# A change to a kernel

A Trainium2 kernel in raw Bass. Each change is traced through the code before it is run; then its result is given, and at the end why.

## The inputs

From the reference program:

~~~python
kernel_name = 'mk_macaron_d1_jaxref_r8_82bf64'
_drawn_inputs = setup_inputs
def setup_inputs(seed: int=0):
    np.random.seed(seed)
    _w = jnp.asarray
    def _L0_attn_setup():
        import jax, jax.numpy as jnp
        import numpy as np
        GAMMA = 0.96875
        H = 128
        B = 4
        L = 256
        key = jax.random.key(seed)
        k0, k1, k2, k3, k4 = jax.random.split(key, 5)
        x = jax.random.normal(k0, (B, L, H), dtype=jnp.float32)
        weight_q = jax.random.normal(k1, (H, H), dtype=jnp.float32) / H
        weight_k = jax.random.normal(k2, (H, H), dtype=jnp.float32) / H
        weight_v = jax.random.normal(k3, (H, H), dtype=jnp.float32) / H
        theta = jax.random.normal(k4, (H,), dtype=jnp.float32) / H
        return {'x': x, 'weight_q': weight_q, 'weight_k': weight_k, 'weight_v': weight_v, 'theta': theta}
    _L0_attn_in = _L0_attn_setup()
    def _L0_ffn_setup():
        import jax, jax.numpy as jnp
        import numpy as np
        B, S, D, H, E, F, K = (2, 128, 128, 16, 8, 512, 2)
        EPS = 1e-05
        def _layernorm(x, g, b):
            mu = jnp.mean(x, axis=-1, keepdims=True)
            var = jnp.mean(jnp.square(x - mu), axis=-1, keepdims=True)
            return (x - mu) * jax.lax.rsqrt(var + EPS) * g + b
        key = jax.random.key(seed)
        ks = jax.random.split(key, 12)
        w = lambda k, shape: jax.random.normal(k, shape, dtype=jnp.float32) * 0.02
        return {'x': jax.random.normal(ks[0], (B, S, D), dtype=jnp.float32), 'ln1_g': jnp.ones((D,), jnp.float32), 'ln1_b': jnp.zeros((D,), jnp.float32), 'ln2_g': jnp.ones((D,), jnp.float32), 'ln2_b': jnp.zeros((D,), jnp.float32), 'Wq': w(ks[1], (D, D)), 'Wk': w(ks[2], (D, D)), 'Wv': w(ks[3], (D, D)), 'Wo': w(ks[4], (D, D)), 'Wg': w(ks[5], (D, E)), 'W1': w(ks[6], (E, D, F)), 'b1': jnp.zeros((E, F), jnp.float32), 'W2': w(ks[7], (E, F, D)), 'b2': jnp.zeros((E, D), jnp.float32)}
    _L0_ffn_in = _L0_ffn_setup()
    _d = {'L0_attn_x': _L0_attn_in['x'], 'L0_attn_weight_q': _L0_attn_in['weight_q'], 'L0_attn_weight_k': _L0_attn_in['weight_k'], 'L0_attn_weight_v': _L0_attn_in['weight_v'], 'L0_attn_theta': _L0_attn_in['theta'], 'L0_ffn_ln1_g': _L0_ffn_in['ln1_g'], 'L0_ffn_ln1_b': _L0_ffn_in['ln1_b'], 'L0_ffn_ln2_g': _L0_ffn_in['ln2_g'], 'L0_ffn_ln2_b': _L0_ffn_in['ln2_b'], 'L0_ffn_Wq': _L0_ffn_in['Wq'], 'L0_ffn_Wk': _L0_ffn_in['Wk'], 'L0_ffn_Wv': _L0_ffn_in['Wv'], 'L0_ffn_Wo': _L0_ffn_in['Wo'], 'L0_ffn_Wg': _L0_ffn_in['Wg'], 'L0_ffn_W1': _L0_ffn_in['W1'], 'L0_ffn_b1': _L0_ffn_in['b1'], 'L0_ffn_W2': _L0_ffn_in['W2'], 'L0_ffn_b2': _L0_ffn_in['b2']}
    _x0 = _d['L0_attn_x']
    _d['L0_attn_x'] = jax.random.normal(jax.random.fold_in(jax.random.key(seed), 1), (4, 1024, 128), dtype=_x0.dtype)
    del _x0
    return _d
def setup_inputs(seed=0):
    import zlib
    import numpy as np
    out = dict(_drawn_inputs(seed))
    spreads = {'L0_ffn_ln1_g': (1.0, 0.6),
     'L0_ffn_ln1_b': (0.0, 0.8),
     'L0_ffn_ln2_g': (1.0, 0.6),
     'L0_ffn_ln2_b': (0.0, 0.737),
     'L0_ffn_b1': (0.0, 0.799),
     'L0_ffn_b2': (0.0, 0.444)}
    factors = {'L0_ffn_Wq': 8.0, 'L0_ffn_Wk': 8.0, 'L0_ffn_Wv': 8.0, 'L0_ffn_Wo': 8.0, 'L0_ffn_W1': 3.011}
    for name, (base, spread) in spreads.items():
        noise = np.random.default_rng([zlib.crc32(name.encode()), seed]).standard_normal(out[name].shape)
        drawn = base * np.exp(spread * noise) if base else spread * noise
        out[name] = jnp.asarray(drawn.astype(out[name].dtype))
    for name, factor in factors.items():
        out[name] = (out[name] * factor).astype(out[name].dtype)
    return out
~~~

## The kernel

This version passes the check below. Parts that the changes do not touch are left out, as marked.

~~~python
from contextlib import ExitStack
import concourse.bass as bass
from concourse import mybir
ALU = mybir.AluOpType
ACT = mybir.ActivationFunctionType
F32 = mybir.dt.float32
I32 = mybir.dt.int32
BF16 = mybir.dt.bfloat16
AX = mybir.AxisListType
P = 128
D = 128
BATCH, SEQ = 4, 1024
TOK = BATCH * SEQ
TILES = TOK // P
CHUNKS = TILES // 4
HEADS, DH = 16, 8
GH = 4
GROUPS = BATCH * HEADS // GH
PAIRS = GH // 2
KT = SEQ // P
ROWS = 64
EXPERTS, FF = 8, 512
FB = FF // P
BLOCKS = EXPERTS * FB
X_LOADS = 4
SLOTS = 256
MOE_TILES = (2 * TOK + EXPERTS * (SLOTS - 1)) // SLOTS
EARLY = -(-(2 * (TOK - SEQ) - EXPERTS * (SLOTS - 1)) // SLOTS)
REST = MOE_TILES - EARLY
REGION = TOK
ROOM = EXPERTS * REGION + MOE_TILES * SLOTS
WIDE = D + 2
AT_PLACE, AT_WEIGHT = D, D + 1
CLEARS = 52
CLEAR = ROOM * WIDE // P // CLEARS
W_B1, W_B2, W_ROW = 2 * FF, 2 * FF + FB, 2 * FF + FB + D
NWT = 5
NY = 8
EPS = 1e-5
SCALE = float(DH) ** -0.5
GAMMA = 0.96875
Q_PARTS = (0, 0, 1, 1, 0, 2)
K_PARTS = (0, 1, 0, 1, 2, 0)
MAX_ROW = 8 * len(Q_PARTS)
SCORE_ROWS = MAX_ROW + 3
C_IDENT, C_MASK, C_ROW, C_COL, C_RANK = 0, 128, 256, 384, 385
C_EARLIER = C_RANK + EXPERTS
C_BASE = C_EARLIER + P
C_STEPS = C_BASE + EXPERTS
C_FULL = C_STEPS + REGION // SLOTS
C_UPTO = C_FULL + REGION // SLOTS
C_TILE = C_UPTO + EXPERTS * EXPERTS
C_FIRST = C_TILE + MOE_TILES
C_DEST = C_FIRST + MOE_TILES
C_SPARE = C_DEST + 2 * KT
C_END = C_SPARE + 2 * MOE_TILES
SMALL = (("table", C_END), ("cols", 8), ("wqkv", 3 * D), ("wo", D), ("wg", EXPERTS), ("rw", 4 * D))
RING = (0, 1, 7)
PV_BANK = 6
LOADS = 2 * 2 * len(Q_PARTS)
def asides(g):
    jobs = {}
    def put(s, *job):
        jobs.setdefault(s, []).append(job)
    b, gi = mixed_batch(g), g % 4
    if b is not None and gi < 2:
        put(0, "cx", 2 * b + gi)
        put(2, "wo", 2 * b + gi)
    if g >= 0:
        put(3, "nm", g, 1)
    if g + 1 < GROUPS:
        put(12, "nm", g + 1, 0)
    if b is not None and gi < 2:
        put(13, "zt", 2 * b + gi)
        put(15, "lg", 2 * b + gi)
    if b is not None and gi == 2:
        put(13, "pre", b)
    if g == GROUPS - 1:
        put(1, "cnt")
        put(14, "cx", CHUNKS - 2)
    if g == -1:
        for c in (2, 3):
            for what in ("turn", "k", "q", "v"):
                put(0, what, c)
        for c in (4, 5, 6, 7):
            for n, what in enumerate(("turn", "k", "q", "v")):
                if 4 * c - 15 + n < 16:
                    put(4 * c - 15 + n, what, c)
    if g == 0:
        put(1, "v", CHUNKS - 1)
    return jobs
def mixed_batch(g):
    return g // 4 - 1 if g >= 4 else None
LAST = CHUNKS - 1
LATE = (("wo", LAST - 1), ("cx", LAST), ("wo", LAST), ("zt", LAST - 1), ("lg", LAST - 1), ("zt", LAST),
        ("lg", LAST), ("pre", BATCH - 1), ("cnt",))
LATE_AT = {0: LATE[2:3], 1: LATE[3:4], 2: LATE[4:5], 3: LATE[5:6], 4: LATE[6:7], 7: LATE[7:9]}
def late(layer, job):
    return layer * len(LATE) + LATE.index(job)
def score_slots():
    order = []
    for layer in range(2):
# ... lines 103 to 115 left out
    for layer in range(2):
# ... lines 117 to 126 left out
S_SLOT = score_slots()
M_SLOT = max_slots()
S_LAST = [S_SLOT[layer, "s", GROUPS - 1, 15, 3] + 1 for layer in range(2)]
M_LAST = [M_SLOT[layer, "ctx", GROUPS - 1, 1] + 1 for layer in range(2)]
def s_bank(i):
    return RING[i % len(RING)]
def m_bank(i):
    return 2 + 2 * (i % 2)
class Chain:
    def __init__(self, eng, sem, apart=None):
        self.eng, self.sem, self.n, self.base, self.apart = eng, sem, 0, 0, apart
    def link(self, ins):
        self.mark(ins)
        self.need()
    def mark(self, ins):
        self.n += 1
        ins.then_inc(self.sem, 1)
    def need(self):
        self.eng.wait_ge(self.sem, self.base + self.n)
        if self.apart and not isinstance(self.base, int):
            self.apart()
    def loop(self, i, per):
        self.start = self.n
        self.base = i * per
    def end(self, times, per):
        assert self.n == self.start + per, (self.n - self.start, per)
        self.n = self.start + times * per
        self.base = 0
def macaron(nc, x_in, small_in, w, out):
    with ExitStack() as ctx:
        def sb(name, shape, dt=F32):
            return ctx.enter_context(nc.sbuf_tensor(name, shape, dt))
        def sem(name):
            return ctx.enter_context(nc.semaphore(name))
# ... lines 161 to 164 left out
        at = dict(zip([name for name, _ in SMALL], [sum(w for _, w in SMALL[:i]) for i in range(len(SMALL))]))
        part = {name: small[:, at[name]:at[name] + w] for name, w in SMALL}
        wqkv_sb, wo_sb, wg_sb, rw_sb, tab = (part[n] for n in ("wqkv", "wo", "wg", "rw", "table"))
        cols = part["cols"]
        ident_b = sb("ident_b", [P, P], BF16)
        st = sb("st", [P, TILES * 6])
# ... lines 171 to 189 left out
        before = sb("before", [P, KT, EXPERTS])
# ... lines 191 to 201 left out
        with ExitStack() as phase:
            def at_(name, shape, dt=F32):
                return phase.enter_context(nc.sbuf_tensor(name, shape, dt))
# ... lines 205 to 207 left out
            vst = [at_(f"vst{i}", [P, KT, GH, 32]) for i in range(2)]
            ct = at_("ct", [P, 512])
            ah = [at_(f"ah{i}", [P, 512])[:, :] for i in range(2)]
            nmax = at_("nmax", [P, 2, 2, 16])
# ... lines 212 to 216 left out
        with ExitStack() as phase:
            def at_(name, shape, dt=F32):
                return phase.enter_context(nc.sbuf_tensor(name, shape, dt))
# ... lines 220 to 223 left out
        with ExitStack() as phase:
            def at_(name, shape, dt=F32):
                return phase.enter_context(nc.sbuf_tensor(name, shape, dt))[:, :]
# ... lines 227 to 240 left out
        rows_dram = nc.dram_tensor("rows_scratch", [ROOM, WIDE], F32, kind="Internal").ap()
        y_dram = nc.dram_tensor("y_scratch", [1 + 2 * 2 * TOK + MOE_TILES * SLOTS, D], F32, kind="Internal").ap()
        part_dram = nc.dram_tensor("part_scratch", [2, BATCH, 2, 3, P, SEQ], BF16, kind="Internal").ap()
        nm_dram = nc.dram_tensor("nm_scratch", [2, 48, P], BF16, kind="Internal").ap()
        ps = ctx.enter_context(nc.psum_tensor("ps", [P, 8, 512], F32))
# ... lines 246 to 255 left out
        max_filled, max_taken = sem("max_filled"), sem("max_taken")
        pv_done, ct_ready = sem("pv_done"), sem("ct_ready")
        split_done = [sem("k_split"), sem("q_split")]
        part_written = sem("part_written")
# ... lines 260 to 287 left out
        def parts(eng, chain, room, a, half):
            dst = [part_sb[a][:, i, half * 512:half * 512 + 512] for i in range(3)]
            chain.link(eng.tensor_copy(dst[0], raw[a]))
            chain.link(eng.tensor_tensor(room, raw[a], dst[0], ALU.subtract))
            chain.link(eng.tensor_copy(dst[1], room))
            return eng.tensor_tensor(dst[2], room, dst[1], ALU.subtract)
        @block.sync
        def _(sp):
            width = TILES * D // X_LOADS
            for i in range(X_LOADS):
                cut = slice(i * width, (i + 1) * width)
                sp.dma_start(x[:, cut], x_in[:, cut]).then_inc(x_loaded[i], 16)
            sp.dma_start(small[:, :], small_in).then_inc(small_loaded, 16)
            def write_parts(layer, c):
                b, half = c // 2, c % 2
                for a in range(2):
                    sp.wait_ge(split_done[a], layer * CHUNKS + c + 1)
                    sp.dma_start(part_dram[layer, b, a].rearrange("i p n -> p i n")[:, :, half * 512:half * 512 + 512],
                                 part_sb[a][:, :, half * 512:half * 512 + 512]).then_inc(part_written, 16)
            def load_stacks(layer, g):
# ... lines 308 to 313 left out
                for a, stack, order in ((0, ks[G % 3], K_PARTS), (1, qs[G % 3], Q_PARTS)):
                    for hb in range(2):
                        for j, part in enumerate(order):
                            src = part_dram[layer, b, a, part, gi * 32:gi * 32 + 32, :].rearrange(
                                "(r h d) n -> h d r n", r=PAIRS, h=2)
                            row = ROWS * hb + 8 * j
                            sp.dma_start(stack[row:row + 8, :, :], src[hb]).then_inc(stack_loaded[G % 3], 16)
            def stack_max(layer, g, half):
                G = layer * GROUPS + g
# ... lines 323 to 332 left out
            def attend(layer):
                write_parts(layer, 0)
                write_parts(layer, 1)
                load_stacks(layer, 0)
                for g in range(-1, GROUPS):
                    if g + 2 < GROUPS:
                        load_stacks(layer, g + 2)
                    if g >= 0:
                        stack_max(layer, g, 1)
                    if g < 0:
                        for c in range(2, 6):
                            write_parts(layer, c)
                    if g + 1 < GROUPS:
                        stack_max(layer, g + 1, 0)
                    if g < 0:
                        for c in range(6, CHUNKS):
                            write_parts(layer, c)
                    if layer == 0 and g < 7:
                        clear_rows(range(CLEARS * (g + 1) // 8, CLEARS * (g + 2) // 8))
            def clear_rows(pieces):
                if pieces[0] == 0:
                    sp.wait_ge(stacks_clear, 1)
                for i in pieces:
                    sp.dma_start(rows_dram.rearrange("(p a) d -> p (a d)", p=P)[:, i * CLEAR:(i + 1) * CLEAR],
                                 wt[0][:, 0:CLEAR]).then_inc(rows_clear, 16)
# ... lines 358 to 360 left out
                def row_of(i):
                    return sp.value_load(listed[0:1, 1, i:i + 1], min_val=0, max_val=ROOM - SLOTS)
# ... lines 363 to 378 left out
                def load_sums(o):
                    for k in range(2):
                        at = 1 + (2 * layer + k) * TOK
                        sp.dma_start(y_sb[:, k, 2 * o:2 * o + 2, :].rearrange("p c n -> p (c n)"),
                                     y_dram[at:at + TOK, :].rearrange("(p r) d -> p (r d)", p=P)[
                                         :, o * 1024:(o + 1) * 1024]).then_inc(y_loaded[o], 16)
# ... lines 385 to 401 left out
        def _(pool):
            def apart():
                pool.nop(nofuse=True)
# ... lines 405 to 424 left out
            def split_max(layer, g, half):
                G = layer * GROUPS + g
# ... lines 427 to 436 left out
            def split_chunk(layer, c):
                for a, name in ((0, "k"), (1, "q")):
                    pool.wait_ge(s_taken, S_SLOT[layer, name, c] + 1)
                    pool.wait_ge(part_written, 32 * (layer * CHUNKS + c // 2 * 2))
                    parts(pool, chain, left, a, c % 2).then_inc(split_done[a], 1)
# ... lines 442 to 453 left out
            def norm2(layer, c):
# ... lines 455 to 464 left out
                pool.wait_ge(zn2_ready, n + 1)
                some = slice(c % 2 * 4, c % 2 * 4 + 4)
                pool.tensor_copy(zn2[:, b % 2, 1, some, 0:D], zn2[:, b % 2, 0, some, 0:D])
                pool.tensor_scalar(zn2[:, b % 2, :, some, AT_PLACE],
# ... lines 469 to 487 left out
                def wide(j):
                    return gs[:, j, :].unsqueeze(2).broadcast_to([P, KT, EXPERTS])
# ... lines 490 to 522 left out
            def root(layer, c):
                n = layer * CHUNKS + c
                pool.wait_ge(ln_ready, n + 1)
                pool.wait_ge(zn2_ready, n)
                chain.link(pool.tensor_scalar(var2[:, :], mv2[:, :, 1], EPS, None, ALU.add))
                pool.tensor_tensor(rs2[:, :], var2[:, :], inverse_root[:, :], ALU.pow).then_inc(root_ready, 1)
# ... lines 529 to 547 left out
            def attend(layer):
                constant_parts()
                pool.wait_ge(norm_ready, 2 * layer + 1)
                pool.memset(carry[:, :], 0.0)
                for g in range(-1, GROUPS):
                    b, gi = mixed_batch(g), g % 4
                    if g >= 0:
                        split_max(layer, g, 1)
                    if g + 1 < GROUPS:
                        values(layer, g + 1)
                    if b is not None and gi < 2:
                        residual(layer, 2 * b + gi)
                    if b is not None and gi == 2:
                        for i in range(4):
                            work(layer, b, i)
                    if b is not None and gi == 3:
                        work(layer, b, 6)
                        work(layer, b, 7)
                        scatter(layer, b, range(0, KT // 2))
                    if g < 0:
                        for c in range(2, 6):
                            split_chunk(layer, c)
                    if g + 1 < GROUPS:
                        split_max(layer, g + 1, 0)
                    if g < 0:
                        for c in range(6, CHUNKS):
                            split_chunk(layer, c)
                    if b is not None and gi < 2:
                        norm2(layer, 2 * b + gi)
                    if b is not None and gi == 2:
                        work(layer, b, 4)
                        work(layer, b, 5)
                        add_before(layer, b)
                    if b is not None and gi == 3:
                        scatter(layer, b, range(KT // 2, KT))
            def retain():
                def one(c, u):
                    pool.wait_ge(rq_ready, c + 1)
                    pool.tensor_tensor(rqd[u].rearrange("p (b t) -> p b t", b=BATCH),
                                       rq[u].rearrange("p (b t) -> p b t", b=BATCH),
                                       tab[:, C_ROW:C_ROW + P].unsqueeze(1).broadcast_to([P, BATCH, P]),
                                       ALU.mult).then_inc(rqd_ready, 1)
                with pool.Fori(0, KT // 2) as i:
                    one(i * 2, 0)
                    one(i * 2 + 1, 1)
                pool.wait_ge(rx_done, KT)
            pool.memset(state[:, :], 0.0)
            pool.memset(ones[:, :], 1.0)
            pool.memset(wt[0][:, :], 0.0)
            chain.link(pool.memset(inverse_root[:, :], -0.5))
            pool.wait_ge(small_loaded, 16)
            for layer in range(2):
                attend(layer)
                send(layer)
                if layer == 0:
                    retain()
        @block.scalar
        def _(act):
            def std(n):
                act.wait_ge(var_ready, n)
                act.activation(sd[:, :], ta[:, :], ACT.Sqrt).then_inc(sd_ready, 1)
            def normed(layer, c):
                if c >= 2:
                    act.wait_ge(s_filled, S_SLOT[layer, "turn", c - 2] + 1)
                for j in range(4):
                    t = c * 4 + j
                    last = act.activation(az[c % 2][:, j * D:(j + 1) * D], x[:, t * D:(t + 1) * D], ACT.Identity,
                                          scale=rstd2[:, t:t + 1], bias=shift[:, t:t + 1])
                last.then_inc(az_ready, 1)
            def aside(layer, job):
                i = S_SLOT[(layer,) + job]
                act.wait_ge(s_filled, i + 1)
                bank = ps[:, s_bank(i), :]
                what = job[0]
                if what == "turn":
                    act.activation(ah[job[1] % 2], bank, ACT.Identity, scale=cols[:, 0:1],
                                   bias=cols[:, 1:2]).then_inc(s_taken, 1)
                    if 2 <= job[1] < CHUNKS - 2:
                        normed(layer, job[1] + 2)
                elif what in ("k", "q"):
                    a, c = "kq".index(what), job[1]
                    if layer or c:
                        act.wait_ge(split_done[a], layer * CHUNKS + c)
                    act.activation(raw[a], bank, ACT.Copy).then_inc(s_taken, 1)
                elif what == "v":
                    b, half = job[1] // 2, job[1] % 2
                    act.activation(values_of[b][:, 4 * half:4 * half + 4, :],
                                   bank.rearrange("p (t n) -> p t n", t=4), ACT.Copy).then_inc(s_taken, 1)
                elif what == "cx":
                    act.activation(cxt[job[1] % 2], bank, ACT.Copy).then_inc(s_taken, 1)
                elif what == "wo":
                    if layer or job[1]:
                        act.wait_ge(x_halved, layer * CHUNKS + job[1])
                    act.activation(wo_out, bank, ACT.Copy).then_inc(s_taken, 1)
                elif what == "zt":
                    act.activation(mtf[job[1] % 2], bank, ACT.Identity, scale=cols[:, 2:3], bias=cols[:, 3:4]).then_inc(s_taken, 1)
                elif what == "lg":
                    b, half = job[1] // 2, job[1] % 2
                    if layer * BATCH + b:
                        act.wait_ge(lm_ready, layer * BATCH + b)
                    act.activation(gate[:, 0, 4 * half:4 * half + 4, :],
                                   bank[:, 0:4 * EXPERTS].rearrange("p (t e) -> p t e", t=4),
                                   ACT.Copy).then_inc(s_taken, 1)
                elif what == "pre":
                    act.activation(pos[:, :, :], bank[:, 0:KT * EXPERTS].rearrange("p (t e) -> p t e", t=KT),
                                   ACT.Copy).then_inc(s_taken, 1)
                elif what == "cnt":
                    act.activation(counts[:, :], bank[:, 0:EXPERTS], ACT.Copy).then_inc(s_taken, 1)
                else:
                    g, half = job[1:]
                    G = layer * GROUPS + g
                    if G:
                        act.wait_ge(nm_written, 16 * (2 * G + half - 1))
                    act.activation(nmt[0:48, half, :], bank.bitcast(BF16)[0:48, 0:P], ACT.Copy).then_inc(s_taken, 1)
            def project(layer):
                std(3 * layer + 1)
                std(3 * layer + 2)
                act.wait_ge(norm_ready, 2 * layer + 1)
                for c in range(2):
                    normed(layer, c)
                for c in range(2):
                    aside(layer, ("turn", c))
                for c in range(2):
                    for what in ("k", "q", "v"):
                        aside(layer, (what, c))
                for c in (2, 3):
                    normed(layer, c)
            def keep_context(layer, g, half):
                G = layer * GROUPS + g
                act.wait_ge(pv_done, 16 * G + 8 * half + 8)
                act.activation(ct[:, :], ps[:, PV_BANK, :], ACT.Copy).then_inc(ct_ready, 1)
            def attend(layer):
                for g in range(-1, GROUPS):
                    G, jobs = layer * GROUPS + g, asides(g)
                    for s in range(16):
                        if s == 2 and g >= 1:
                            keep_context(layer, g - 1, 1)
                        if s == 10 and g >= 0:
                            keep_context(layer, g, 0)
                        if s == 2 and g % 4 == 2 and mixed_batch(g) is not None:
                            expo(layer, mixed_batch(g))
                        for u in range(GH):
                            if u == 2:
                                for job in jobs.get(s, ()):
                                    aside(layer, job)
                            if g < 0:
                                continue
                            i = S_SLOT[layer, "s", g, s, u]
                            act.wait_ge(s_filled, i + 1)
                            step = G * 16 + s
                            if u == 0 and step >= 3:
                                act.wait_ge(pv_done, step - 2)
                            act.activation(pbuf[:, step % 3, u, :], ps[:, s_bank(i), :], ACT.Exp,
                                           scale=SCALE).then_inc(s_taken, 1)
                keep_context(layer, GROUPS - 1, 1)
            def late_aside(layer, job):
                i = late(layer, job)
                act.wait_ge(late_filled, i + 1)
                bank = ps[:, i % 2, :]
                what = job[0]
                if what == "cx":
                    ins = act.activation(cxt[job[1] % 2], bank, ACT.Copy)
                elif what == "zt":
                    ins = act.activation(mtf[job[1] % 2], bank, ACT.Identity, scale=cols[:, 2:3], bias=cols[:, 3:4])
                elif what == "lg":
                    half = job[1] % 2
                    act.wait_ge(lm_ready, layer * BATCH + BATCH - 1)
                    ins = act.activation(gate[:, 0, 4 * half:4 * half + 4, :],
                                         bank[:, 0:4 * EXPERTS].rearrange("p (t e) -> p t e", t=4), ACT.Copy)
                elif what == "pre":
                    ins = act.activation(pos[:, :, :], bank[:, 0:KT * EXPERTS].rearrange("p (t e) -> p t e", t=KT),
                                         ACT.Copy)
                else:
                    ins = act.activation(counts[:, :], bank[:, 0:EXPERTS], ACT.Copy)
                ins.then_inc(late_taken[i % 2], 1)
            def copy_rows(layer, c):
                b, some = BATCH - 1, slice(c % 2 * 4, c % 2 * 4 + 4)
                act.wait_ge(zn2_ready, layer * CHUNKS + c + 1)
                act.activation(zn2[:, b % 2, 1, some, 0:D], zn2[:, b % 2, 0, some, 0:D], ACT.Copy).then_inc(copied, 1)
            def expo(layer, b):
                act.wait_ge(lm_ready, layer * BATCH + b + 1)
                act.activation(gate[:, 2, :, :], gate[:, 1, :, :], ACT.Exp).then_inc(ex_ready, 1)
            def mix(layer):
                late_aside(layer, ("cx", LAST))
                for i in range(MOE_TILES):
                    if i == 6:
                        expo(layer, BATCH - 1)
                    n = layer * MOE_TILES + i
                    act.wait_ge(wt_loaded[n % NWT], 16 * (n // NWT + 1))
                    if n >= 2:
                        act.wait_ge(y_filled, n - 1)
                    for f in range(FB):
                        if f % 2 == 0:
                            act.wait_ge(h_filled, 2 * n + f // 2 + 1)
                        act.activation(mh[n % 2][:, f, :], ps[:, 2 + 2 * (n % 2) + f // 2, f % 2 * SLOTS:f % 2 * SLOTS + SLOTS],
                                       ACT.Gelu_apprx_tanh, bias=wt[n % NWT][:, W_B1 + f:W_B1 + f + 1]
                                       ).then_inc(gelu_done, 1)
                    for job in LATE_AT.get(i, ()):
                        if job[0] != "wo":
                            late_aside(layer, job)
                    if i in (1, 3):
                        copy_rows(layer, LAST - 1 if i == 1 else LAST)
            def retain():
                act.wait_ge(theta_z, 1)
                act.activation(cols[:, 6:7], cols[:, 5:6], ACT.Exp).then_inc(theta_e, 1)
                std(3)
                act.wait_ge(norm_ready, 2)
                act.wait_ge(theta_e, 2)
                def normed_x(c, u, first):
                    if not first:
                        act.wait_ge(rz_turned, c - 1)
                    for b in range(BATCH):
                        t = c + b * KT
                        last = act.activation(zn[u][:, b * D:(b + 1) * D], x[:, bass.ds(t * D, D)], ACT.Identity,
                                              scale=rstd[:, bass.ds(t, 1)], bias=shift[:, bass.ds(t, 1)])
                    last.then_inc(rz_ready, 1)
                def operands(c, u, first):
                    if not first:
                        act.wait_ge(ro_done, c - 1)
                    act.wait_ge(rq_done, c + 1)
                    act.activation(rq[u], ps[:, 0, :], ACT.Copy, scale=cols[:, 7:8]).then_inc(rq_ready, 1)
                    act.wait_ge(rk_done, c + 1)
                    act.activation(rk[u], ps[:, 1, :], ACT.Copy).then_inc(rk_ready, 1)
                    act.wait_ge(rkv_done, c + 1)
                    act.activation(rkd[u].rearrange("p (b d) -> p b d", b=BATCH),
                                   ps[:, 2:4, :].rearrange("p a (b n) -> p (a b) n", b=2)[:, :, D:2 * D],
                                   ACT.Copy, scale=tab[:, C_COL:C_COL + 1]).then_inc(rkd_ready, 1)
                normed_x(0, 0, True)
                normed_x(1, 1, True)
                operands(0, 0, True)
                normed_x(2, 0, False)
                operands(1, 1, True)
                normed_x(3, 1, False)
                with act.Fori(1, KT // 2 - 1) as i:
                    for u in range(2):
                        operands(i * 2 + u, u, False)
                        normed_x(i * 2 + (u + 2), u, False)
                operands(KT - 2, 0, False)
                operands(KT - 1, 1, False)
            act.wait_ge(small_loaded, 16)
            for layer in range(2):
                project(layer)
                attend(layer)
                mix(layer)
                if layer == 0:
                    retain()
        @block.vector
        def _(dve):
            chain = Chain(dve, dve_seq)
            def tile_stats(t):
                dve.bn_stats(st[:, bass.ds(t * 6, 6)], x[:, bass.ds(t * D, D)]).then_inc(stats_done, 1)
# ... lines 799 to 810 left out
            def project(layer):
# ... lines 812 to 830 left out
                for c in range(2):
                    for a, name in ((0, "k"), (1, "q")):
                        dve.wait_ge(s_taken, S_SLOT[layer, name, c] + 1)
                        parts(dve, chain, ct[:, :], a, c).then_inc(split_done[a], 1)
            def context(layer, g, half):
                i = M_SLOT[layer, "ctx", g, half]
# ... lines 837 to 845 left out
            def top(layer, g, s, u):
                i = M_SLOT[layer, "m", g, s, u]
                half, kh, j = s // 8, s % 8 // 4, s % 4
                if g and s % 8 == 0 and u == 0:
                    dve.wait_ge(neg_ready, 2 * (layer * GROUPS + g) - 1 + half)
                dve.wait_ge(max_filled, i + 1)
                bank = m_bank(i)
                dve.tensor_reduce(nmax[:, half, kh, 4 * j + 2 * u:4 * j + 2 * u + 2], ps[:, bank:bank + 2, :],
                                  AX.X, ALU.max, negate=True).then_inc(max_taken, 1)
            def both_halves(layer, g, half):
                dve.wait_ge(max_taken, M_SLOT[layer, "m", g, 8 * half + 7, 1] + 1)
                if layer * GROUPS + g:
                    dve.wait_ge(nm_ready, 2 * (layer * GROUPS + g) - 1 + half)
                dve.tensor_tensor(negm[:, half, :], nmax[:, half, 0, :], nmax[:, half, 1, :],
                                  ALU.min).then_inc(neg_ready, 1)
            def attend(layer):
                for g in range(-1, GROUPS):
                    for s in range(16):
                        if g + 1 < GROUPS:
                            top(layer, g + 1, s, 0)
                        if s == 0 and g >= 0:
                            both_halves(layer, g, 1)
                        if s == 8 and g + 1 < GROUPS:
                            both_halves(layer, g + 1, 0)
                        if g + 1 < GROUPS:
                            top(layer, g + 1, s, 1)
                        if s == 4 and g >= 1:
                            context(layer, g - 1, 1)
                        if s == 12 and g >= 0:
                            context(layer, g, 0)
                        mix_early(layer, g, s)
# ... lines 877 to 947 left out
            def wide(i):
                return gs[:, i, :].unsqueeze(2).broadcast_to([P, KT, EXPERTS])
            def ln2_stats(layer, c):
                dve.wait_ge(x2_ready, layer * (CHUNKS - 2) + c + 1)
                for j in range(4):
                    last = dve.bn_stats(st2[:, j, :], x2[:, j * D:(j + 1) * D])
                chain.mark(last)
            def ln2_mean(layer, c):
                chain.need()
                if layer or c:
                    dve.wait_ge(zn2_ready, layer * CHUNKS + c)
                for j in range(4):
                    last = dve.bn_aggr(mv2[:, j, :], st2[:, j, :])
                last.then_inc(ln_ready, 1)
            REDUCE_AT = {0: 0, 3: 1, 4: 2, 5: 3, 7: 4, 10: 5, 12: 6}
# ... lines 963 to 1082 left out
            GATE_STEPS = 27
# ... lines 1084 to 1090 left out
            def tiles_of(first_step, compare):
                chain.link(dve.tensor_tensor(over, counts[0:1, :].unsqueeze(2).broadcast_to([1, e, per]),
                                             tab[0:1, first_step:first_step + per].unsqueeze(1)
                                             .broadcast_to([1, e, per]), compare))
                chain.link(dve.tensor_reduce(n_of, over, AX.X, ALU.add))
            def running(n):
                chain.link(dve.tensor_tensor(part_n, upto, n.unsqueeze(1).broadcast_to([1, e, e]), ALU.mult))
                chain.link(dve.tensor_reduce(ends, part_n, AX.X, ALU.add))
# ... lines 1099 to 1125 left out
            def list_counts(layer):
                j = late(layer, ("cnt",))
                dve.wait_ge(late_taken[j % 2], j // 2 + 1)
                tiles_of(C_STEPS, ALU.is_gt)
                dve.tensor_tensor(ahead[:, 0:e - 1], n_of[:, 0:e - 1], used[:, 1:e], ALU.subtract)
                chain.link(dve.tensor_tensor(to_do, n_of, used, ALU.subtract))
                running(to_do)
            def list_rest(layer):
                expert, row = expert_rows(REST, ahead)
                chain.link(dve.scalar_tensor_tensor(out=row, in0=used[:, 0:1].broadcast_to([1, REST]),
                                                    scalar=float(SLOTS), in1=row, op0=ALU.mult, op1=ALU.add))
                dve.tensor_copy(listed[:, 0, EARLY:MOE_TILES], expert)
                dve.tensor_copy(listed[:, 1, EARLY:MOE_TILES], row).then_inc(list_ready, 1)
            def mix(layer):
                first = layer * MOE_TILES
                def take_turned(i):
                    n = first + i
                    dve.wait_ge(mx_turned, n + 1)
                    if n >= 2:
                        dve.wait_ge(h_filled, 2 * n - 2)
                    dve.tensor_scalar(mx[n % 2][:, :], ps[:, 2 + 2 * (n % 2), 0:SLOTS], cols[:, 2:3], cols[:, 3:4],
                                      ALU.mult, ALU.add).then_inc(mx_ready, 1)
# ... lines 1148 to 1200 left out
                def turned_z(c, u):
                    dve.wait_ge(rz_turned, c + 1)
                    dve.tensor_copy(rzt[u], ps[:, 7, :]).then_inc(rzt_ready, 1)
                def values(c, u):
                    dve.wait_ge(rkd_ready, c + 1)
                    dve.tensor_copy(rv[u].rearrange(b4, b=BATCH),
                                    ps[:, 2:4, :].rearrange("p a (b n) -> p (a b) n", b=2)[:, :, 0:D]
                                    ).then_inc(rv_ready, 1)
                def result(c):
                    dve.wait_ge(ro_done, c + 1)
                    xs = x[:, :].rearrange(b4, b=BATCH)[:, :, bass.ds(c * D, D)]
                    dve.tensor_tensor(xs, ps[:, 5, :].rearrange(b4, b=BATCH), xs, ALU.add).then_inc(rx_done, 1)
                def result_stats(c):
                    dve.wait_ge(rx_done, c + 1)
                    dve.nop(nofuse=True)
                    for b in range(BATCH):
                        tile_stats(c + b * KT)
# ... lines 1218 to 1249 left out
                    retain()
        @block.tensor
        def _(pe):
            mm = pe.matmul
            def turn4(bank, src):
                for j in range(4):
                    last = pe.transpose(ps[:, bank, j * P:(j + 1) * P], src[:, j * P:(j + 1) * P], ident)
                return last
            def s_slot(*key):
                i = S_SLOT[key]
                if i >= len(RING):
                    pe.wait_ge(s_taken, i + 1 - len(RING))
                return s_bank(i)
            def m_slot(*key):
                i = M_SLOT[key]
                if i >= 2:
                    pe.wait_ge(max_taken, i - 1)
                return m_bank(i)
            def aside(layer, job):
                what = job[0]
                if what == "turn":
                    c = job[1]
                    pe.wait_ge(az_ready, layer * CHUNKS + c + 1)
                    bank = s_slot(layer, *job)
                    turn4(bank, az[c % 2]).then_inc(s_filled, 1)
                elif what in ("k", "q"):
                    c, first = job[1], D * "qk".index(what)
                    pe.wait_ge(s_taken, S_SLOT[layer, "turn", c] + 1)
                    bank = s_slot(layer, *job)
                    mm(ps[:, bank, :], wqkv_sb[:, first:first + D], ah[c % 2], start=True,
                       stop=True).then_inc(s_filled, 1)
                elif what == "v":
                    c = job[1]
                    bank = s_slot(layer, *job)
                    for j in range(4):
                        last = mm(ps[:, bank, j * D:(j + 1) * D], ah[c % 2][:, j * P:(j + 1) * P],
                                  wqkv_sb[:, 2 * D:3 * D], start=True, stop=True)
                    last.then_inc(s_filled, 1)
                elif what == "cx":
                    c = job[1]
                    pe.wait_ge(max_taken, M_SLOT[layer, "ctx", 4 * (c // 2) + 3, c % 2] + 1)
                    bank = s_slot(layer, *job)
                    turn4(bank, cx[:, c * 512:(c + 1) * 512]).then_inc(s_filled, 1)
                elif what == "wo":
                    pe.wait_ge(s_taken, S_SLOT[layer, "cx", job[1]] + 1)
                    bank = s_slot(layer, *job)
                    for j in range(4):
                        last = mm(ps[:, bank, j * P:(j + 1) * P], cxt[job[1] % 2][:, j * P:(j + 1) * P], wo_sb[:, :],
                                  start=True, stop=True)
                    last.then_inc(s_filled, 1)
                elif what == "zt":
                    c = job[1]
                    pe.wait_ge(zn2_ready, layer * CHUNKS + c + 1)
                    bank = s_slot(layer, *job)
                    for j in range(4):
                        last = pe.transpose(ps[:, bank, j * P:(j + 1) * P], zn2[:, c // 2 % 2, 0, c % 2 * 4 + j, 0:D], ident)
                    last.then_inc(s_filled, 1)
                elif what == "lg":
                    pe.wait_ge(s_taken, S_SLOT[layer, "zt", job[1]] + 1)
                    bank = s_slot(layer, *job)
                    for j in range(4):
                        last = mm(ps[:, bank, j * EXPERTS:(j + 1) * EXPERTS], mtf[job[1] % 2][:, j * P:(j + 1) * P], wg_sb[:, :],
                                  start=True, stop=True)
                    last.then_inc(s_filled, 1)
                elif what == "pre":
                    pe.wait_ge(before_ready, layer * BATCH + job[1] + 1)
                    bank = s_slot(layer, *job)
                    to = ps[:, bank, 0:KT * EXPERTS]
                    mm(to, tab[:, C_EARLIER:C_EARLIER + P], gate[:, 8].rearrange("p t e -> p (t e)"), start=True,
                       stop=False)
                    mm(to, ones[:, :], before[:, :, :].rearrange("p t e -> p (t e)"), start=False,
                       stop=True).then_inc(s_filled, 1)
                elif what == "cnt":
                    pe.wait_ge(before_ready, layer * BATCH + BATCH - 1)
                    bank = s_slot(layer, *job)
                    mm(ps[:, bank, 0:EXPERTS], ones[:, :], carry[:, :], start=True, stop=True).then_inc(s_filled, 1)
                else:
                    g, half = job[1:]
                    pe.wait_ge(nm_ready, 2 * (layer * GROUPS + g) + half + 1)
                    bank = s_slot(layer, *job)
                    pe.transpose(ps[:, bank, :].bitcast(BF16)[:, 0:P], nm[:, half, :],
                                 ident_b[:, :]).then_inc(s_filled, 1)
            def project(layer):
                for c in range(2):
                    aside(layer, ("turn", c))
                for c in range(2):
                    for what in ("k", "q", "v"):
                        aside(layer, (what, c))
            def score(layer, g, s, u):
                G = layer * GROUPS + g
                if s % 8 == 0 and u == 0:
                    pe.wait_ge(nm_stacked[s // 8], 32 * (G + 1))
                bank = s_slot(layer, "s", g, s, u)
                rows = slice(u % 2 * ROWS, u % 2 * ROWS + SCORE_ROWS)
                mm(ps[:, bank, :], ks[G % 3][rows, u // 2, s % 8 * P:(s % 8 + 1) * P],
                   qs[G % 3][rows, u // 2, s // 8 * 512:s // 8 * 512 + 512], start=True,
                   stop=True).then_inc(s_filled, 1)
            def top(layer, g, s, pair):
                G = layer * GROUPS + g
                half, kh, j = s // 8, s % 8 // 4, s % 4
                if s == 0 and pair == 0:
                    pe.wait_ge(stack_loaded[G % 3], 16 * LOADS * (G // 3 + 1))
                bank = m_slot(layer, "m", g, s, pair)
                for hb in range(2):
                    rows = slice(hb * ROWS, hb * ROWS + MAX_ROW)
                    first = half * 512 + j * P
                    last = mm(ps[:, bank + hb, :], qs[G % 3][rows, pair, first:first + P],
                              ks[G % 3][rows, pair, kh * 512:kh * 512 + 512], start=True, stop=True)
                last.then_inc(max_filled, 1)
            def weigh(layer, g, s, part):
                G = layer * GROUPS + g
                if part == 0:
                    pe.wait_ge(s_taken, S_SLOT[layer, "s", g, s, 3] + 1)
                    if s == 0:
                        pe.wait_ge(vst_ready, G + 1)
                    if s % 8 == 0 and (G or s):
                        pe.wait_ge(ct_ready, G * 2 + s // 8)
                cut = slice(256 * part, 256 * part + 256)
                for u in range(GH):
                    last = mm(ps[32 * u:32 * u + 32, PV_BANK, cut], vst[G % 2][:, s % 8, u, :],
                              pbuf[:, (G * 16 + s) % 3, u, cut], start=(s % 8 == 0 and part == 0),
                              stop=(s % 8 == 7), skip_group_check=True)
                if part == 1:
                    last.then_inc(pv_done, 1)
            def weigh_late(layer, g, s, part):
                if s < 2 and g >= 1:
                    weigh(layer, g - 1, s + 14, part)
                elif s >= 2 and g >= 0:
                    weigh(layer, g, s - 2, part)
            def turn_context(layer, g, half):
                pe.wait_ge(ct_ready, 2 * (layer * GROUPS + g) + half + 1)
                bank = m_slot(layer, "ctx", g, half)
                turn4(bank, ct[:, :]).then_inc(max_filled, 1)
            def attend(layer):
                for g in range(-1, GROUPS):
                    jobs = asides(g)
                    for s in range(16):
                        if g >= 0:
                            score(layer, g, s, 0)
                            score(layer, g, s, 1)
                        for job in jobs.get(s, ()):
                            aside(layer, job)
                        if g + 1 < GROUPS:
                            top(layer, g + 1, s, 0)
                        weigh_late(layer, g, s, 0)
                        if g >= 0:
                            score(layer, g, s, 2)
                            score(layer, g, s, 3)
                        if g + 1 < GROUPS:
                            top(layer, g + 1, s, 1)
                        weigh_late(layer, g, s, 1)
                        if s == 4 and g >= 1:
                            turn_context(layer, g - 1, 1)
                        if s == 12 and g >= 0:
                            turn_context(layer, g, 0)
                for s in (14, 15):
                    for part in range(2):
                        weigh(layer, GROUPS - 1, s, part)
                pe.wait_ge(s_taken, S_LAST[layer])
                late_aside(layer, ("wo", LAST - 1))
                turn_context(layer, GROUPS - 1, 1)
                late_aside(layer, ("cx", LAST))
            def late_aside(layer, job):
                i = late(layer, job)
                if i >= 2:
                    pe.wait_ge(late_taken[i % 2], i // 2)
                bank, what = i % 2, job[0]
                if what == "cx":
                    c = job[1]
                    pe.wait_ge(max_taken, M_SLOT[layer, "ctx", GROUPS - 1, 1] + 1)
                    last = turn4(bank, cx[:, c * 512:(c + 1) * 512])
                elif what == "wo":
                    c = job[1]
                    if c == LAST:
                        j = late(layer, ("cx", c))
                        pe.wait_ge(late_taken[j % 2], j // 2 + 1)
                    else:
                        pe.wait_ge(s_taken, S_SLOT[layer, "cx", c] + 1)
                    for j in range(4):
                        last = mm(ps[:, bank, j * P:(j + 1) * P], cxt[c % 2][:, j * P:(j + 1) * P], wo_sb[:, :],
                                  start=True, stop=True)
                elif what == "zt":
                    c = job[1]
                    pe.wait_ge(zn2_ready, layer * CHUNKS + c + 1)
                    for j in range(4):
                        last = pe.transpose(ps[:, bank, j * P:(j + 1) * P],
                                            zn2[:, c // 2 % 2, 0, c % 2 * 4 + j, 0:D], ident)
                elif what == "lg":
                    c = job[1]
                    j = late(layer, ("zt", c))
                    pe.wait_ge(late_taken[j % 2], j // 2 + 1)
                    for j in range(4):
                        last = mm(ps[:, bank, j * EXPERTS:(j + 1) * EXPERTS], mtf[c % 2][:, j * P:(j + 1) * P],
                                  wg_sb[:, :], start=True, stop=True)
                elif what == "pre":
                    pe.wait_ge(before_ready, layer * BATCH + BATCH)
                    to = ps[:, bank, 0:KT * EXPERTS]
                    mm(to, tab[:, C_EARLIER:C_EARLIER + P], gate[:, 8].rearrange("p t e -> p (t e)"), start=True,
                       stop=False)
                    last = mm(to, ones[:, :], before[:, :, :].rearrange("p t e -> p (t e)"), start=False, stop=True)
                else:
                    last = mm(ps[:, bank, 0:EXPERTS], ones[:, :], carry[:, :], start=True, stop=True)
                last.then_inc(late_filled, 1)
            def mix(layer):
                first = layer * MOE_TILES
                def turn_in(i):
                    n = first + i
                    pe.wait_ge(xt_loaded[n % NWT], 16 * (n // NWT + 1))
                    if n >= 2:
                        pe.wait_ge(gelu_done, FB * (n - 1))
                    for h in range(2):
                        last = pe.transpose(ps[:, 2 + 2 * (n % 2), h * P:(h + 1) * P], xt[n % NWT][:, h, 0:D], ident)
                    last.then_inc(mx_turned, 1)
                def up(i):
                    n = first + i
                    pe.wait_ge(mx_ready, n + 1)
                    pe.wait_ge(wt_loaded[n % NWT], 16 * (n // NWT + 1))
                    for f in range(FB):
                        last = mm(ps[:, 2 + 2 * (n % 2) + f // 2, f % 2 * SLOTS:f % 2 * SLOTS + SLOTS],
                                  wt[n % NWT][:, f * P:(f + 1) * P], mx[n % 2][:, :], start=True, stop=True)
                        if f % 2:
                            last.then_inc(h_filled, 1)
                def down(i):
                    n = first + i
                    pe.wait_ge(gelu_done, FB * (n + 1))
                    if n >= 2:
                        pe.wait_ge(my_ready, n - 1)
                    for h in range(2):
                        for f in range(FB):
                            last = mm(ps[:, 6 + n % 2, h * D:(h + 1) * D], mh[n % 2][:, f, h * P:(h + 1) * P],
                                      wt[n % NWT][:, FF + f * P:FF + (f + 1) * P], start=(f == 0),
                                      stop=(f == FB - 1))
                    last.then_inc(y_filled, 1)
                pe.wait_ge(max_taken, M_LAST[layer])
                turn_in(0)
                for i in range(MOE_TILES + 1):
                    if i < MOE_TILES:
                        up(i)
                    if i + 1 < MOE_TILES:
                        turn_in(i + 1)
                    if i >= 1:
                        down(i - 1)
                    for job in LATE_AT.get(i, ()):
                        late_aside(layer, job)
            def retain():
                pe.wait_ge(x_final, TILES)
                def turn_z(c, u, first=False):
                    pe.wait_ge(rz_ready, c + 1)
                    if not first:
                        pe.wait_ge(rzt_ready, c)
                    turn4(7, zn[u]).then_inc(rz_turned, 1)
                def products(c, u):
                    pe.wait_ge(rzt_ready, c + 1)
                    mm(ps[:, 0, :], rw_sb[:, 0:D], rzt[u], start=True, stop=True).then_inc(rq_done, 1)
                    mm(ps[:, 1, :], rw_sb[:, D:2 * D], rzt[u], start=True, stop=True).then_inc(rk_done, 1)
                    for b in range(BATCH):
                        last = mm(ps[:, 2 + b // 2, b % 2 * 256:b % 2 * 256 + 256], rzt[u][:, b * P:(b + 1) * P],
                                  rw_sb[:, 2 * D:4 * D], start=True, stop=True)
                    last.then_inc(rkv_done, 1)
                def step(c, u, first=False, last=False):
                    if not last:
                        turn_z(c + 1, 1 - u)
                    cuts = [slice(b * P, (b + 1) * P) for b in range(BATCH)]
                    pe.wait_ge(rq_ready, c + 1)
                    pe.wait_ge(rk_ready, c + 1)
                    if not first:
                        pe.wait_ge(ram_ready, c)
                    for cut in cuts:
                        end = mm(ps[:, 4, cut], rk[u][:, cut], rq[u][:, cut], start=True, stop=True)
                    end.then_inc(ra_done, 1)
                    pe.wait_ge(rkd_ready, c + 1)
# ... lines 1521 to 1525 left out
                    if not last:
                        for cut in cuts:
                            end = mm(ps[:, 6, cut], rkd[u][:, cut], rv[u][:, cut], start=True, stop=True)
                        end.then_inc(rst_done, 1)
                    pe.wait_ge(ram_ready, c + 1)
                    pe.wait_ge(rqd_ready, c + 1)
                    if not first:
                        pe.wait_ge(rx_done, c)
                    for cut in cuts:
                        mm(ps[:, 5, cut], ram[:, cut], rv[u][:, cut], start=True, stop=False)
                        end = mm(ps[:, 5, cut], rqd[u][:, cut], state[:, cut], start=False, stop=True)
                    end.then_inc(ro_done, 1)
                turn_z(0, 0, first=True)
# ... lines 1539 to 1588 left out
def kernel(**inputs):
# ... lines 1590 to 1595 left out
    args = [nc.dram_tensor(f"in_{name}", a.shape, mybir.dt.from_np(a.dtype), kind="ExternalInput").ap()
            for name, a in arrays.items()]
    out = nc.dram_tensor("result", (P, TILES * D), F32, kind="ExternalOutput").ap()
# ... lines 1599 to 1602 left out
~~~

## The check

Each version is built for the chip and then run in the instruction-level simulator with its race detector on. The run must end, and the outputs must be finite and agree with the reference within bounds. A version can fail by a data race, a semaphore race, a deadlock, NaN or inf, wrong values, a read of memory that it has not written, or a refusal by the build. The simulator fills memory that was never written with NaN and refuses most reads of bytes that still belong to an earlier tile. The race detector takes semaphore waits and drains, with what follows from them, as order. Queue order serves between TensorE's matmuls and transposes, except in the row-tile case below; on another engine it does not order a compute instruction's write after an earlier compute instruction's read, whatever the distance. It also counts as data races, when nothing orders them, two engines on one PSUM bank and 32-partition quadrant, reads included; two matmuls from different row tiles of one tiling mode into one bank and quadrant; and two Pool instructions in which different Q7 cores both read or both write the same 16 partitions, the cores being counted from each operand's start partition. A wait on an engine's compute instruction covers its earlier compute instructions. Most reads of SBUF or PSUM bytes last written under another tensor's name are refused, padding included.

## Change 1, to the kernel above

~~~diff
--- before.py
+++ after.py
@@ -675,7 +675,9 @@
             def keep_context(layer, g, half):
                 G = layer * GROUPS + g
                 act.wait_ge(pv_done, 16 * G + 8 * half + 8)
-                act.activation(ct[:, :], ps[:, PV_BANK, :], ACT.Copy).then_inc(ct_ready, 1)
+                for part in range(2):
+                    cut = slice(256 * part, 256 * part + 256)
+                    act.activation(ct[:, cut], ps[:, PV_BANK, cut], ACT.Copy).then_inc(ct_ready, 1)
             def attend(layer):
                 for g in range(-1, GROUPS):
                     G, jobs = layer * GROUPS + g, asides(g)
@@ -1362,8 +1364,8 @@
                     pe.wait_ge(s_taken, S_SLOT[layer, "s", g, s, 3] + 1)
                     if s == 0:
                         pe.wait_ge(vst_ready, G + 1)
-                    if s % 8 == 0 and (G or s):
-                        pe.wait_ge(ct_ready, G * 2 + s // 8)
+                if s % 8 == 0 and (G or s):
+                    pe.wait_ge(ct_ready, 2 * (G * 2 + s // 8) - 1 + part)
                 cut = slice(256 * part, 256 * part + 256)
                 for u in range(GH):
                     last = mm(ps[32 * u:32 * u + 32, PV_BANK, cut], vst[G % 2][:, s % 8, u, :],
@@ -1377,7 +1379,7 @@
                 elif s >= 2 and g >= 0:
                     weigh(layer, g, s - 2, part)
             def turn_context(layer, g, half):
-                pe.wait_ge(ct_ready, 2 * (layer * GROUPS + g) + half + 1)
+                pe.wait_ge(ct_ready, 2 * (2 * (layer * GROUPS + g) + half + 1))
                 bank = m_slot(layer, "ctx", g, half)
                 turn4(bank, ct[:, :]).then_inc(max_filled, 1)
             def attend(layer):
~~~

### Trace

1. Hunks in order.
   - `keep_context`: the one copy of bank 6 (`PV_BANK`) into `ct` becomes two, columns 0:256 then 256:512. Each increments `ct_ready`, so a call now adds 2.
   - `weigh`: the `ct_ready` wait leaves the `if part == 0` block. It now runs for both parts, with value `2 * (G * 2 + s // 8) - 1 + part`.
   - `turn_context`: the wait value doubles to `2 * (2 * (layer * GROUPS + g) + half + 1)`.

2. Do the counts agree? Context number k = 2G + half leaves `ct_ready` at 2k+1 after its first copy and 2k+2 after its second.
   - For G=0, s=0 there is no wait.
   - For G=0, s=8, the values are 1 (part 0) and 2 (part 1): half 0 of context 0, then all of it.
   - For G=1, s=0 they are 3 and 4, for context 1.
   - For G=31 (last group of layer 1), s=8, they are 2·63−1 = 125 and 126, for context 62.
   - `turn_context` for G=0, half 0 waits for 2, and for G=31, half 1 for 128, which is 2·64.
   
   No wait asks for more than arrives, so the counts hold. Only ScalarE is shown incrementing `ct_ready`, in queue order, so neither value is ambiguous on the printed lines.

3. Is `ct` overwritten while TensorE still transposes it? `keep_context(g, 0)` waits for `pv_done` at 16G+8, which `weigh(g, 7, 1)` gives at loop step s=9. `turn_context(g-1, 1)` was issued at s=4, before it on the TensorE queue. A wait on an engine's compute instruction covers its earlier compute instructions. The first new copy inherits this wait and so does the second, being later in the same queue. This closes.

4. Is each `ct` half whole before it is read? `turn4(bank, ct[:, :])` reads all 512 columns, and its wait needs both increments. It closes. `project` on VectorE also uses `ct` as scratch; some of its waits are left out and are not guessed at.

5. Does the accumulation survive the split? `start=(s % 8 == 0 and part == 0)` clears the written-bits of the whole bank in each quadrant, while columns 256:512 may not yet be copied. The Trainium skill's PSUM page says that this clears bits and not data, so those columns keep the old sum for the second copy. Part 1 writes them with start false onto clear bits and overwrites, after waiting for the second copy. The values are right in this respect.

6. May part 0 write bank 6 while the second copy reads it? Part 0 at G=0, s=8 waits for `ct_ready >= 1`, given by the copy of columns 0:256. The second activation then reads `ps[:, 6, 256:512]` on all 128 partitions. The four matmuls of part 0 write `ps[32 * u:32 * u + 32, 6, 0:256]`, so each quadrant of the bank is touched by both engines. The columns are disjoint, but the PSUM page says a collision is per bank and quadrant, and disjoint columns of one bank still raise it.

7. Does another wait order part 0 after the second copy? ScalarE calls `keep_context(g, 0)` at s=10, before that step's exponentials. TensorE reaches `weigh(g, 8, 0)` at its own s=10.
   - `weigh` waits for `s_taken` of score (8, 3), taken by ScalarE at s=8, before both copies.
   - `score(g, 10, 0)` and `score(g, 10, 1)` need the bank taken three slots earlier. Around them the slots are 9's and 10's scores, with no asides at s=10 for g ≥ 0; the latter's need is score (9, 2). This is also before the copies.
   - `top` waits on `max_taken` from VectorE, which does not follow from the second copy on printed lines; `stack_loaded` is tested only at s=0.
   
   Nothing reaches past the first copy.

8. The other boundary: `weigh(g, 0, 0)` runs at s=2 with value 4G−1, and `keep_context(g-1, 1)` runs on ScalarE at s=2. Its `s_taken` wait is for score (0, 3), again before the copies. A `wo` aside may sit at s=2, waiting for a `cx` taken at s=0, which does not help either. The same gap recurs in each group.

9. Part 1 and the later steps: part 1 waits for the even count, so it is behind both copies. The operands are legal: fp32 PSUM read by ScalarE, fp32 SBUF written, with 256-column slices.

10. Weighing: counts, `ct` reuse and accumulation hold. The fault is bank 6, where TensorE writes columns 0:256 behind an increment that covers only the first copy, while ScalarE's read of columns 256:512 is unordered with it. It is first met at layer 0, g=0, s=10. The forecast is a data race by PSUM bank conflict.

Verdict before the run: it fails with a data race (chance of passing: 4 in 100).

### Result

The version failed with a data race.

~~~text
PsumBankConflict: PSUM bank conflict (core 0): PE WRITE(ps) and the earlier Activation READ(ps) both use PSUM bank 6, partitions 0-31, and nothing orders them: the earlier instruction is Activation instruction #110 and engine PE is only synchronized with Activation instructions through #109.
Prior Instruction I-6428 : ACT Activation out=[dt.float32@ct_set+256:[[512, 128], [1, 256]]] in=[dt.float32@ps_set+3328:[[4096, 128], [1, 256]], 0, 1, 0] func=ActivationFunctionType.Copy  update:S[ct_ready]++1
Current Instruction I-17571 :  PE Matmult wait:S[ct_ready]>=1 out=[dt.float32@ps_set+3072:[[4096, 32], [1, 256]]] in=[dt.float32@pbuf_set+4096:[[6144, 128], [1, 256]], dt.float32@vst0_set:[[1024, 128], [1, 32]]] start_tensor_calc=True stop_tensor_calc=False tile_size=(128, 32) tile_position=(0, 0) 
~~~

## Trying a fix

Steps 6 and 7 found it: the PE write is `weigh` part 0, bank 6, partitions 0-31, behind `ct_ready` >= 1; the unordered Activation read #110 is the copy of columns 256:512. Dividing the copy by partitions gives each engine its own quadrants and keeps the early start.

~~~diff
--- before.py
+++ after.py
@@ -677,6 +677,6 @@
                 act.wait_ge(pv_done, 16 * G + 8 * half + 8)
                 for part in range(2):
-                    cut = slice(256 * part, 256 * part + 256)
-                    act.activation(ct[:, cut], ps[:, PV_BANK, cut], ACT.Copy).then_inc(ct_ready, 1)
+                    rows = slice(64 * part, 64 * part + 64)
+                    act.activation(ct[rows, :], ps[rows, PV_BANK, :], ACT.Copy).then_inc(ct_ready, 1)
             def attend(layer):
                 for g in range(-1, GROUPS):
@@ -1365,8 +1365,8 @@
                     if s == 0:
                         pe.wait_ge(vst_ready, G + 1)
-                if s % 8 == 0 and (G or s):
-                    pe.wait_ge(ct_ready, 2 * (G * 2 + s // 8) - 1 + part)
                 cut = slice(256 * part, 256 * part + 256)
                 for u in range(GH):
+                    if part == 0 and u % 2 == 0 and s % 8 == 0 and (G or s):
+                        pe.wait_ge(ct_ready, 2 * (G * 2 + s // 8) - 1 + u // 2)
                     last = mm(ps[32 * u:32 * u + 32, PV_BANK, cut], vst[G % 2][:, s % 8, u, :],
                               pbuf[:, (G * 16 + s) % 3, u, cut], start=(s % 8 == 0 and part == 0),
~~~

The odd count covers partitions 0-63 before matmuls u = 0 and 1; the even count covers 64-127 before u = 2 and 3. Part 1 follows both waits in the queue. Each quadrant's own start matmul clears only its bits, so no uncopied sum is disturbed. Counts still reach two per context, and `turn_context` still needs both. The residual risk is a left-out `ct_ready` user or a conflict tracked more coarsely than a quadrant. Chance of passing: 91 in 100.

The patched version passed the check.

The pass confirms that the half-partition copies and their two waits satisfy the race detector and that the counts still complete; nothing was run on a chip. The patch cures the fault: the matmuls into each pair of quadrants now wait for the copy that reads them, and partitions 64-127 may still be read while 0-63 are written. It gives up the column split, so part 0 needs both counts before it ends.

## Why change 1 failed

The deciding rule is on the Trainium skill's PSUM page: two engines conflict by bank and 32-partition quadrant, so disjoint columns do not help. Before the change, one copy and one increment per context protected these lines, since part 0 waited for that count before any matmul into the bank. A run on a chip could be harmed if the accesses overlap: that page reports `PSUM_COLLISION` and wrong data for colliding reads, even at disjoint columns.

The trace in hindsight. The forecast of a data race was right, and step 6 decided it. The result bears out step 7's finding that nothing reaches past the first copy, and the printed wait value fits the first meeting that step 10 names.

Step 7's need for score (9, 2) holds by the slot count: `score(g, 10, 1)` takes the bank of the slot three earlier, and `asides(g)` puts no job at 9 or 10 for g ≥ 0. That slot order rests on the left-out `score_slots`, and the `max_taken` remark partly on unprinted lines.

The patched version shows that an early start needed only another direction of cut: by partitions, along whole quadrants.

To carry over. When one PSUM evacuation is split into column pieces with a semaphore count each, check that every access by another engine to any column of that bank and quadrant, reads included, is ordered before or after the copy of each piece.
